# A change to a kernel

A Trainium2 kernel in raw Bass. Each change is traced through the code before it is run; then its result is given, and at the end why.

## The inputs

From the reference program:

~~~python
kernel_name = 'mk_flamingo_gated_d2_seqx_r4_cf8d42'
~~~

The reference program's inputs, by name, type and shape:

~~~text
x: float32 [16, 112, 256]
ctx_1024: float32 [16, 375, 256]
mask_BxS2_bk0: bool [16, 375]
g_xattn: float32 [2]
g_ffn: float32 [2]
L0_xattn_kv_gate: float32 []
L0_xattn_gamma_media: float32 [256]
L0_xattn_beta_media: float32 [256]
L0_xattn_gamma_lat: float32 [256]
L0_xattn_beta_lat: float32 [256]
L0_xattn_Wq: float32 [256, 512]
L0_xattn_Wk: float32 [256, 512]
L0_xattn_Wv: float32 [256, 512]
L0_xattn_Wout: float32 [512, 256]
L0_ffn_gate_w: float32 [8, 256]
L0_ffn_w1: float32 [8, 512, 256]
L0_ffn_w2: float32 [8, 256, 512]
L0_ffn_w3: float32 [8, 512, 256]
L1_xattn_g1: float32 [256]
L1_xattn_b1: float32 [256]
L1_xattn_g2: float32 [256]
L1_xattn_b2: float32 [256]
L1_xattn_Wq: float32 [256, 1024]
L1_xattn_Wkv: float32 [256, 2048]
L1_xattn_Wout: float32 [1024, 256]
L1_ffn_w1: float32 [1024, 256]
L1_ffn_conv_w: float32 [1024, 1, 3]
L1_ffn_conv_b: float32 [1024]
L1_ffn_w2: float32 [256, 1024]
~~~

## The kernel

This version passes the check below. Parts that the changes do not touch are left out, as marked.

~~~python
from contextlib import ExitStack
import concourse.bass as bass
from concourse import mybir
F32 = mybir.dt.float32
F16 = mybir.dt.float16
BF16 = mybir.dt.bfloat16
U8 = mybir.dt.uint8
I32 = mybir.dt.int32
ALU = mybir.AluOpType
ACT = mybir.ActivationFunctionType
AX = mybir.AxisListType
NSEQ, TOK, DIM = 16, 112, 256
CTX = 375
CT, CP = 3, 125
KEYS = TOK + CTX
KW = 488
KB = 2
HD = 64
EXPERTS, EB = 8, 4
FB = 8
CHUNK = 512
WSCALE = 64.0
LN_EPS = 1e-5
MASKED = 1e30
ROUND = 12582912.0
# ... lines 26 to 35 left out
V_GAMMA, V_BETA, V_GLAT, V_BLAT = 0, 2, 4, 6
V_CONVW, V_CONVB = 16, 16 + 3 * FB
NVEC = V_CONVB + FB
V_GATED = NVEC
A_STEPS = 4 * NSEQ
PAIRS = A_STEPS + 8 * NSEQ
FIRST_STEP, LAST_STEP = -9, PAIRS + 21
PT_BUFS = 5
BATCHES = ((0, 6), (6, 16))
# ... lines 45 to 50 stand in the diff
    return 0 if j < A_STEPS else 1
def seq_of(j):
    return j // 4 if j < A_STEPS else (j - A_STEPS) // 8
def seq_of_group(g):
    return g if g < NSEQ else (g - NSEQ) // 2
def start_b(n):
    return A_STEPS + 8 * n
def batch_of(n):
    return 0 if n < BATCHES[0][1] else 1
def routed(b):
    return 4 * (BATCHES[b][1] - 1) + 10
def scatters(b):
    n0, n1 = BATCHES[b]
# ... lines 64 to 66 left out
def tile(b, i):
    return i + (TILES[0] if b else 0)
def micro(j):
    found = [None, None, None]
    for b in range(2):
        i = j - first_tile_step(b)
        if 0 <= i < TILES[b]:
            found[0], found[2] = ("up", b, i, 0), ("up", b, i, 1)
        if 0 <= i - 1 < TILES[b]:
            found[1] = ("down", b, i - 1)
    return found
def slack(g):
# ... lines 79 to 84 stand in the diff
    tasks = []
    for n in range(NSEQ):
        if j == 4 * n + 10 + slack(n):
            tasks.append(("m_gate", n))
        if j == 4 * n + 9 + slack(n):
            tasks.append(("m_turn", n))
    for g in range(PAIRS // 4):
        if j == 4 * g + 6 + slack(g):
            tasks.append(("o_turn", g))
# ... lines 94 to 101 stand in the diff
    if j == WSUM_STEP:
        tasks.append(("wsum", 0))
    return tasks
def late(j):
    tasks = []
    for n in range(NSEQ):
        if j == 4 * n - 8:
            tasks.append(("p_turn", n, 0))
        if j == 4 * n - 7:
# ... lines 111 to 126 stand in the diff
WSUM_STEP = 31
FFN_SUM_STEP, FFN_STEP = 26, 32
L1_STEP = 41
# ... lines 130 to 135 left out
def ordinals():
    x0, x1 = [], []
    for j in range(FIRST_STEP, LAST_STEP + 1):
        if is_pair(j + 2):
            x0.append(("q", j + 2))
        for t in early(j):
            (x0 if t[0] in X0_TASKS else x1).append(t)
# ... lines 143 to 166 left out
def build(nc, x_in, ctx_in, mask_in, weights_in, ffn_in, vectors_in, router_in, gates_in, out):
    with ExitStack() as stack:
# ... lines 169 to 172 left out
        def sem(name):
            return stack.enter_context(nc.semaphore(name))
# ... lines 175 to 179 left out
        xs = [dram(f"moe_rows_{b}", (128 * TILES[b], 2 * DIM), F16) for b in range(2)]
# ... lines 181 to 188 left out
        vec = sb("vectors", [128, NVEC + 2 * KB])
        gates = sb("gates", [128, 5])
        tgate = sb("tanh_gates", [128, 4])
        tgs = sb("tanh_gates_unscaled", [128, 4])
# ... lines 193 to 195 left out
        before = sb("earlier_token", [128, 128], F16)
# ... lines 197 to 209 left out
        X = sb("x", [TOK, NSEQ, DIM])
# ... lines 211 to 225 left out
        ctxb = sb("context", [128, 2, CT, DIM])
# ... lines 227 to 236 left out
        xr = sb("moe_rows", [128, XR_SLOTS, 2 * DIM], F16)
# ... lines 238 to 257 left out
        hacts = [flat[:, 0:FB * TOK].rearrange("p (b t) -> p b t", b=FB) for flat in (late0, ctx_flat)]
        hpads = [late0[:, 896 + 456 * j:896 + 456 * (j + 1)].rearrange("p (b t) -> p b t", b=4)
                 for j in range(2)]
        q2T = ctx_flat[:, 896:896 + 448].bitcast(F16).rearrange("p (k t) -> p k t", k=FB)
        rate = late0[:, 1808:1808 + TOK]
        rate2 = ctx_flat[:, 1344:1344 + TOK]
        fs = late0[0:TOK, 1920:1928]
        xnf = late1[0:TOK, 0:DIM]
        xqh = late1[0:TOK, 256:256 + DIM // 2].bitcast(F16)
        xqT = late1[:, 384:384 + TOK].bitcast(F16).rearrange("p (k t) -> p k t", k=KB)
        side = late1[:, 1024:1024 + 4 * TOK].rearrange("p (m t) -> p m t", m=4)
        yg = late1[0:TOK, 512:512 + 2 * DIM].rearrange("p (a d) -> p a d", a=2)
        bS = [ps("bank_scores_0"), ps("bank_scores_1")]
        bR = [ps(f"bank_ring_{i}") for i in range(RING)]
        bO, bX0, bX1 = ps("bank_out"), ps("bank_x0"), ps("bank_x1")
        bX1h = bX1[:].bitcast(F16)
        pool_own = sem("pool_own")
# ... lines 275 to 281 stand in the diff
        ex_hi, ex_split = sem("ex_hi"), sem("ex_split")
        l1_hi, l1_split = sem("l1_hi"), sem("l1_split")
        ex_stored = [sem("ex_stored_0"), sem("ex_stored_1")]
        wsum_ready, wsum_spread, ffn_rounded = sem("wsum_ready"), sem("wsum_spread"), sem("ffn_rounded")
        rows_zeroed = sem("rows_zeroed")
        stats_ready = {s: sem(f"stats_ready_{s}") for s in "PBMF"}
        rstd_ready = {s: sem(f"rstd_ready_{s}") for s in "PBMF"}
        ctx_normed, lat_normed = sem("ctx_normed"), sem("lat_normed")
        ctx_hi = {0: sem("ctx_hi_A"), 1: sem("ctx_hi_B")}
        ctx_lo = {0: sem("ctx_lo_A"), 1: sem("ctx_lo_B")}
        lat_hi = {0: sem("lat_hi_A"), 1: sem("lat_hi_B")}
# ... lines 293 to 314 left out
        y_stored = [sem("y_stored_0"), sem("y_stored_1")]
        gathered, combined = sem("gathered"), sem("combined")
# ... lines 317 to 322 stand in the diff
            at = (2 * chunk + part) * CHUNK + col
            return W[:, at:at + n]
# ... lines 325 to 341 left out
        def out_chunk(g):
            return L0_O if g < NSEQ else L1_O + 2 * ((g - NSEQ) % 2)
        def latent_vec(c, kb):
            return vec[:, c + kb:c + kb + 1], vec[:, c + KB + kb:c + KB + kb + 1]
        def turns_done(u):
            return 16 * (u // PT_BUFS + 1)
        block = stack.enter_context(nc.Block())
        STEPS = range(FIRST_STEP, LAST_STEP + 8)
# ... lines 350 to 362 stand in the diff
            def load_rows(b, i):
                t = tile(b, i)
                if i == 0:
                    sp.wait_ge(scattered[b], 16 * len(scatters(b)))
                if t >= 2:
                    sp.wait_ge(up_ready, 2 * (t - 2) + 2)
                sp.dma_start_transpose(xT[:, t % 2], xs[b][128 * i:128 * i + 128, :])\
                    .then_inc(xt_loaded[t % 2], 16)
            def load_expert(b, i, part):
                t = tile(b, i)
                if i == 0 and part == 0:
                    sp.wait_ge(slots_ready, b + 1)
                    sp.wait_ge(ex_stored[0], 32 * 4)
                    sp.wait_ge(ex_stored[1], 32 * 4)
                e = sp.value_load(ids[b][0:1, i:i + 1], min_val=0, max_val=EXPERTS - 1)
                if part == 0:
                    if t >= 2:
                        sp.wait_ge(up_ready, 2 * (t - 2) + 2)
                    sp.dma_start(eup[:, t % 2], up_dram[e]).then_inc(up_loaded[t % 2], 16)
                else:
                    if t >= 2:
                        sp.wait_ge(x0_filled, X0_AT[("down",) + ((b, i - 2) if i >= 2 else (0, TILES[0] - 2 + i))])
                    sp.dma_start(edown[:, t % 2], down_dram[e]).then_inc(down_loaded[t % 2], 16)
            def store_result(b, i):
                t = tile(b, i)
                sp.wait_ge(x0_drained, X0_AT[("down", b, i)])
                sp.dma_start(ys[b][128 * i:128 * i + 128, :], yo[:, t % 2]).then_inc(y_stored[t % 2], 16)
            def turn_probs(u):
                if u >= PT_BUFS:
                    sp.wait_ge(values_summed, u - PT_BUFS + 1)
                else:
                    sp.wait_ge(zeros_set, 1)
                sp.wait_ge(probs_split, u + 1)
# ... lines 396 to 398 left out
            for j in STEPS:
                if (j - 3) % 4 == 0 and 0 < (j + 5) // 4 < NSEQ:
                    load_mask(0, (j + 5) // 4)
                for n in range(NSEQ):
                    if j == start_b(n) - 6:
                        load_mask(1, n)
                for b in range(2):
# ... lines 406 to 411 left out
                    if 0 <= i + 1 < TILES[b]:
                        load_rows(b, i + 1)
                    if 2 <= i + 1 < TILES[b]:
                        load_expert(b, i + 1, 0)
# ... lines 416 to 422 stand in the diff
                    for u in (2 * j, 2 * j + 1):
                        turn_probs(u)
                for b in range(2):
                    i = j - first_tile_step(b)
                    if 0 <= i - 1 < TILES[b]:
                        store_result(b, i - 1)
            sp.wait_ge(stored, 16 * NSEQ)
        @block.gpsimd
        def _(pool):
# ... lines 432 to 463 left out
            def rstd(stage, n, cols):
# ... lines 465 to 470 left out
            def split_context(n, kb, layer):
                pool.wait_ge(x1_drained, X1_AT[("p_turn", n, kb)])
                if n == 0 and kb == 0:
                    pool.wait_ge(vectors_loaded, 48)
                c = 8 * layer + kb
                after(pool.tensor_scalar(aff[:, 0:CTX], rawT[:, kb], vec[:, c + V_GAMMA:c + V_GAMMA + 1],
                                         vec[:, c + V_BETA:c + V_BETA + 1], ALU.mult, ALU.add))
                pool.wait_ge(ctx_hi[layer], 2 * n + kb + 1)
                pool.tensor_tensor(kv[layer][:, n % 2, kb, 1, TOK:KEYS], aff[:, 0:CTX],
                                   kv[layer][:, n % 2, kb, 0, TOK:KEYS], ALU.subtract)\
                    .then_inc(ctx_lo[layer], 1)
                pool.wait_ge(ctx_lo[layer], 2 * n + kb + 1)
            def split_latents(layer, n):
                pool.wait_ge(x1_drained, X1_AT[("bp"[layer == 0] + "_lat", n)])
                if layer == 0:
                    places = [(latq[:, n % 2, :, 1], latq[:, n % 2, :, 0], V_GLAT),
                              (kv[0][:, n % 2, :, 1, 0:TOK], kv[0][:, n % 2, :, 0, 0:TOK], V_GATED)]
                    if n == 0:
                        pool.wait_ge(gates_scaled, 1)
                else:
                    places = [(kv[1][:, n % 2, :, 1, 0:TOK], kv[1][:, n % 2, :, 0, 0:TOK], 8 + V_GLAT)]
                for i, (_, _, c) in enumerate(places):
                    for kb in range(KB):
                        scale, shift = latent_vec(c, kb)
                        last = pool.tensor_scalar(affl[:, i, kb], latT[:, kb], scale, shift, ALU.mult, ALU.add)
                after(last)
                pool.wait_ge(lat_hi[layer], n + 1)
                for i, (lo, hi, _) in enumerate(places):
                    last = pool.tensor_tensor(lo, affl[:, i], hi, ALU.subtract)
                after(last)
                a, b = (MASKED, 0.0) if layer == 0 else (-MASKED, MASKED)
                if n >= 2 or layer:
                    used = 2 * (4 * (n - 2) + 4) if layer == 0 else 2 * max(A_STEPS, start_b(n - 1))
                    if layer and n < 2:
                        used = 2 * (A_STEPS - 4 * (1 - n))
                    pool.wait_ge(scores_masked, used)
                pool.wait_ge(mask_loaded, 16 * (layer * NSEQ + n + 1))
                pool.tensor_scalar(mask[:, n % 2, TOK:KEYS], mask8[:], a, b, ALU.mult, ALU.add)\
                    .then_inc(kv_ready[layer], 1)
            def split_row(n):
                pool.wait_ge(row_hi, n + 1)
                slot = n % XR_SLOTS
                pool.tensor_tensor(xr[0:TOK, slot, DIM:2 * DIM], xnm[:], xr[0:TOK, slot, 0:DIM],
                                   ALU.subtract).then_inc(row_ready, 1)
            def split_probs(u):
                pool.wait_ge(probs_ready, u + 1)
                pool.tensor_tensor(PR[:, u % 4, 1, 0:KEYS], S[:, u % 4, 0:KEYS],
                                   PR[:, u % 4, 0, 0:KEYS], ALU.subtract).then_inc(probs_split, 1)
            def split_hidden(b, i, half):
# ... lines 520 to 522 left out
                if t >= 2:
                    pool.wait_ge(x0_filled, X0_AT[("down",) + ((b, i - 2) if i >= 2 else (0, TILES[0] - 2 + i))])
                pool.wait_ge(gated, h + 1)
                after(pool.tensor_copy(aT[:, t % 2, 0, 2 * half:2 * half + 2], f))
                pool.tensor_tensor(aT[:, t % 2, 1, 2 * half:2 * half + 2], f,
                                   aT[:, t % 2, 0, 2 * half:2 * half + 2], ALU.subtract).then_inc(act_split, 1)
# ... lines 529 to 535 stand in the diff
                    xr[0:TOK, n % XR_SLOTS], None).then_inc(scattered[b], 16)
            def gather(n):
                b = batch_of(n)
                if n == 0:
                    pool.wait_ge(l1_split, L1_CHUNKS)
                if n == BATCHES[b][0]:
                    last = tile(b, TILES[b] - 1)
# ... lines 543 to 550 left out
            def conv_sides(n, j):
                pool.wait_ge(conv_begun, 2 * n + j + 1)
                if n or j:
                    pool.wait_ge(conv_done, 2 * n + j)
                for tap in (1, 2):
                    c = V_CONVW + FB * tap + 4 * j
                    w_tap = vec[:, c:c + 4].rearrange("p (m o) -> p m o", o=1).to_broadcast([128, 4, TOK])
                    after(pool.tensor_tensor(side, hpads[j][:, :, tap:tap + TOK], w_tap, ALU.mult))
                    last = pool.tensor_tensor(hacts[n % 2][:, 4 * j:4 * j + 4, :], hacts[n % 2][:, 4 * j:4 * j + 4, :],
                                              side, ALU.add)
                    if tap == 1:
                        after(last)
                last.then_inc(conv_done, 1)
            def f_scale(n, j):
                h = hacts[n % 2][:, 4 * j:4 * j + 4, :]
                pool.wait_ge(x1_drained, X1_AT[("f_rate", n)])
                after(pool.tensor_tensor(h, h, rate2.rearrange("p (o t) -> p o t", o=1).to_broadcast([128, 4, TOK]),
# ... lines 568 to 574 stand in the diff
                    if j == p_step(n, -8, -10):
                        rstd("P", n, CT + 1)
                    if j == 4 * n + 8 + slack(n):
# ... lines 578 to 584 stand in the diff
                        split_row(t[1])
# ... lines 586 to 623 stand in the diff
            def load_raw(r, at, n, src, col):
                act_e.dma_start(raw[:, at, 0:n * CHUNK], src[:, col * CHUNK:(col + n) * CHUNK])\
                    .then_inc(raw_loaded[at], 16)
# ... lines 627 to 629 left out
            act_e.activation(tgate[:], gates[:, 0:4], ACT.Tanh).then_inc(gates_ready, 1)
            def load_context(n):
                if n >= 2:
                    act_e.wait_ge(x1_filled, X1_AT[("p_turn", n - 2, 1)])
                act_e.dma_start(ctxb[0:CP, n % 2], ctx_in[n].rearrange("(t p) d -> p t d", p=CP))\
                    .then_inc(ctx_loaded[n % 2], 16)
# ... lines 636 to 638 left out
            def reload_context(n):
                if n < 2:
                    act_e.wait_ge(spilled[n % 2], 16 * (NSEQ // 2))
                else:
# ... lines 643 to 657 stand in the diff
                    act_e.dma_start(up_dram[e], eup[:, e % 2]).then_inc(ex_stored[e % 2], 16)
                    act_e.dma_start(down_dram[e], edown[:, e % 2]).then_inc(ex_stored[e % 2], 16)
                    if e + 2 < EXPERTS:
# ... lines 661 to 671 left out
            def round_chunk(c):
                if c % 4 == 0:
                    act_e.wait_ge(raw_loaded[c // 4], 16)
                act_e.activation(w(c, 0, 0, CHUNK), raw4(c), ACT.Copy, scale=WSCALE).then_inc(l0_hi, 1)
            def round_expert(c):
# ... lines 677 to 681 left out
                act_e.activation(expert_half(c, 0), expert_raw(c), ACT.Copy, scale=WSCALE).then_inc(ex_hi, 1)
            def round_l1_chunk(c):
                if c % 4 == 0:
                    act_e.wait_ge(raw_loaded[c // 4 % 2], 16 * (7 + c // 8))
                act_e.activation(w(L0_CHUNKS + c, 0, 0, CHUNK), raw4(c), ACT.Copy, scale=WSCALE).then_inc(l1_hi, 1)
# ... lines 687 to 710 left out
            def round_v(j):
# ... lines 712 to 714 left out
                act_e.activation(vN[:, j % 2, 0], bank("v", j)[:].rearrange("p (t d) -> p t d", t=4), ACT.Copy,
                                 scale=1 / WSCALE).then_inc(v_hi, 1)
# ... lines 717 to 723 left out
            def copy_result(b, i):
                t = tile(b, i)
                act_e.wait_ge(x0_filled, X0_AT[("down", b, i)])
                if t >= 2:
                    act_e.wait_ge(y_stored[t % 2], 16 * (t // 2))
                act_e.activation(yo[:, t % 2], bX0[:, 0:DIM], ACT.Copy).then_inc(x0_drained, 1)
            def part(task):
                name, n = task[0], task[1]
                if name == "p_turn":
# ... lines 733 to 736 left out
                    act_e.activation(kv[1][:, n % 2, kb, 0, TOK:KEYS], rawT[:, kb], ACT.Identity,
                                     scale=vec[:, 8 + kb + V_GAMMA:9 + kb + V_GAMMA],
                                     bias=vec[:, 8 + kb + V_BETA:9 + kb + V_BETA]).then_inc(ctx_hi[1], 1)
                elif name == "b_lat":
# ... lines 741 to 743 left out
                    for kb in range(KB):
                        scale, shift = latent_vec(8 + V_GLAT, kb)
                        last = act_e.activation(kv[1][:, n % 2, kb, 0, 0:TOK], latT[:, kb], ACT.Identity,
                                                scale=scale, bias=shift)
                    last.then_inc(lat_hi[1], 1)
                elif name == "o_turn":
                    act_e.wait_ge(x1_filled, X1_AT[task])
                    act_e.activation(oT[:, 0], bX1[:, 0:4 * TOK].rearrange("p (m t) -> p m t", m=4),
                                     ACT.Copy).then_inc(o_hi, 1)
# ... lines 753 to 760 stand in the diff
                elif name == "f_up":
                    conv(n, task[2])
            def round_context(n):
                if n >= 2:
                    act_e.wait_ge(v_ready, 4 * (n - 1))
                for kb in range(KB):
                    act_e.wait_ge(x1_drained, X1_AT[("p_turn", n, kb)])
                    act_e.activation(kv[0][:, n % 2, kb, 0, TOK:KEYS], rawT[:, kb], ACT.Identity,
                                     scale=vec[:, kb + V_GAMMA:kb + V_GAMMA + 1],
                                     bias=vec[:, kb + V_BETA:kb + V_BETA + 1]).then_inc(ctx_hi[0], 1)
            def round_latents(n):
                act_e.wait_ge(x1_drained, X1_AT[("p_lat", n)])
                if n == 0:
                    act_e.wait_ge(gates_scaled, 1)
                for dst, c in ((latq[:, n % 2], V_GLAT), (kv[0][:, n % 2, :, :, 0:TOK], V_GATED)):
                    for kb in range(KB):
                        scale, shift = latent_vec(c, kb)
                        last = act_e.activation(dst[:, kb, 0], latT[:, kb], ACT.Identity, scale=scale, bias=shift)
                last.then_inc(lat_hi[0], 1)
            def conv(n, j):
                act_e.wait_ge(x1_drained, X1_AT[("f_up", n, j)])
                for i in range(4):
                    b = 4 * j + i
                    last = act_e.activation(hacts[n % 2][:, b, :], hpads[j][:, i, 0:TOK], ACT.Identity,
                                            scale=vec[:, V_CONVW + b:V_CONVW + b + 1],
# ... lines 786 to 798 stand in the diff
                if (j + 2) % 4 == 0 and 0 <= (j + 2) // 4 < NSEQ:
                    spill_context((j + 2) // 4)
                for n in range(NSEQ):
# ... lines 802 to 825 left out
                for t in late(j - 1):
                    part(t)
                if halves_in_step(j):
# ... lines 829 to 840 stand in the diff
                    round_l1_chunk(c)
                for b in range(2):
                    if j == routed(b) + 2:
                        act_e.wait_ge(route_shifted, b + 1)
                        nb = BATCHES[b][1] - BATCHES[b][0]
# ... lines 846 to 851 left out
        def _(pe):
            pe.wait_ge(consts_set, 1)
            pe.wait_ge(zeros_set, 1)
# ... lines 855 to 915 left out
            def sum_values(j):
                pe.wait_ge(v_split, j + 1)
                for h in range(2):
# ... lines 919 to 924 left out
                    for t in range(4):
                        for a, b in PASSES:
                            at = TOK * (4 * a + t)
# ... lines 928 to 931 left out
            def up(b, i, half):
# ... lines 933 to 939 left out
                for q in range(4):
                    mat, m = q // 2, 2 * half + q % 2
                    k = 0
                    for kb in range(KB):
                        for a, c in PASSES:
                            at = (2 * (2 * mat + kb) + a) * CHUNK + 128 * m
# ... lines 946 to 949 left out
            def down(b, i):
                t = tile(b, i)
                pe.wait_ge(x0_drained, X0_AT[("down", b, i)] - 1)
# ... lines 953 to 955 left out
                for m in range(EB):
                    for a, c in PASSES:
                        at = (2 * (m // 2) + c) * CHUNK + DIM * (m % 2)
# ... lines 959 to 967 left out
            def part(task):
# ... lines 969 to 1038 left out
                elif name == "f_up":
                    j = task[2]
                    for i in range(4):
                        for kb in range(KB):
# ... lines 1043 to 1046 left out
                elif name == "f_max":
                    j = task[2]
                    pe.wait_ge(ffn_act, 2 * n + j + 1)
                    for i in range(4):
                        last = pe.transpose(bX1[0:TOK, 128 * i:128 * i + 128], hacts[n % 2][:, 4 * j + i, :], idf[:])
                    last.then_inc(x1_filled, 1)
                elif name == "f_rate":
                    pe.wait_ge(rate_ready, n + 1)
                    pe.matmul(bX1[:, 0:TOK], fs[:, 6:7].to_broadcast([TOK, 128]), idf[0:TOK, 0:TOK],
# ... lines 1056 to 1061 stand in the diff
                    last.then_inc(x1_filled, 1)
            for j in STEPS:
                if j == 0:
# ... lines 1065 to 1093 left out
        def _(dve):
            dve.memset(PR[:, :, :, KEYS:512], 0.0)
            for t in PT:
                dve.memset(t[:, 8 * TOK:8 * TOK + 16], 0.0)
# ... lines 1098 to 1111 stand in the diff
                                         ALU.subtract).then_inc(l0_split, 1)
            def split_expert(c):
                dve.wait_ge(ex_hi, c + 1)
                dve.scalar_tensor_tensor(expert_half(c, 1), expert_raw(c), WSCALE, expert_half(c, 0), ALU.mult,
                                         ALU.subtract).then_inc(ex_split, 1)
            def split_l1_chunk(c):
                dve.wait_ge(l1_hi, c + 1)
                dve.scalar_tensor_tensor(w(L0_CHUNKS + c, 1, 0, CHUNK), raw4(c), WSCALE,
                                         w(L0_CHUNKS + c, 0, 0, CHUNK), ALU.mult, ALU.subtract)\
                    .then_inc(l1_split, 1)
            def quantise_ffn_weights(j):
                for c in range(2 * (j - FFN_SUM_STEP), 2 * (j - FFN_SUM_STEP) + 2):
                    if 0 <= c < 8:
                        if c % 4 == 0:
                            dve.wait_ge(raw_loaded[c // 4], 16 * 6)
                        last = dve.tensor_reduce(wabs[:, c:c + 1], raw4(c), AX.X, ALU.add,
# ... lines 1128 to 1133 left out
                if 0 <= i < 8:
                    chunk, at = raw4(i), i * CHUNK
# ... lines 1136 to 1139 left out
                    dve.tensor_scalar(wffn[:, at:at + CHUNK], chunk, 1.0, None, ALU.min).then_inc(ffn_rounded, 1)
# ... lines 1141 to 1149 left out
            def split_q(j):
                dve.wait_ge(q_hi, j + 1)
                dve.scalar_tensor_tensor(qT[:, j % 2, 1, :], bX0[:, 0:TOK], -0.125 / WSCALE, qT[:, j % 2, 0, :],
                                         ALU.mult, ALU.subtract).then_inc(x0_drained, 1)
            def split_k(j):
                dve.wait_ge(k_hi, j + 1)
                dve.scalar_tensor_tensor(kT[:, j % 2, 1, :], bank("k", j)[:, 0:KW], 1 / WSCALE, kT[:, j % 2, 0, :],
                                         ALU.mult, ALU.subtract).then_inc(k_split, 1)
            def split_v(j):
                dve.wait_ge(v_hi, j + 1)
                dve.scalar_tensor_tensor(vN[:, j % 2, 1].rearrange("p t d -> p (t d)"), bank("v", j)[:], 1 / WSCALE,
                                         vN[:, j % 2, 0].rearrange("p t d -> p (t d)"),
                                         ALU.mult, ALU.subtract).then_inc(v_split, 1)
            def norm_out(g):
# ... lines 1164 to 1168 left out
                dve.tensor_tensor(wide[:].rearrange("p (h d) -> p h d", h=8),
                                  bO[0:TOK, :].rearrange("p (h d) -> p h d", h=8),
                                  rinv[:].rearrange("p (h o) -> p h o", o=1).to_broadcast([TOK, 8, HD]),
                                  ALU.mult).then_inc(out_normed, 1)
            def stats(stage, n):
                at = 4 + "MBF".index(stage)
                dve.bn_stats(bn[0:TOK, at, :], X[:, n])
                dve.drain()
                dve.bn_aggr(mv[stage][0:TOK, 0, :], bn[0:TOK, at, :]).then_inc(stats_ready[stage], 1)
            def p_norm_context(n):
                dve.wait_ge(ctx_loaded[n % 2], 16 * (n // 2 + 1))
# ... lines 1180 to 1187 stand in the diff
                    dve.bn_aggr(mv["P"][0:CP, t, :], bn[0:CP, t, :])
                dve.bn_aggr(mv["P"][0:TOK, CT, :], bn[0:TOK, CT, :]).then_inc(stats_ready["P"], 1)
            def p_apply(n):
                dve.wait_ge(rstd_ready["P"], n + 1)
                r = rs["P"]
                for t in range(CT):
                    last = dve.tensor_scalar(ctxb[0:CP, n % 2, t, :], ctxb[0:CP, n % 2, t, :],
                                             mv["P"][0:CP, t, 0:1], r[0:CP, t:t + 1], ALU.subtract, ALU.mult)
                last.then_inc(ctx_normed, 1)
                if n:
                    dve.wait_ge(x1_filled, X1_AT[("p_lat", n - 1)])
                dve.tensor_scalar(xn[:], X[:, n], mv["P"][0:TOK, CT, 0:1], r[0:TOK, CT:CT + 1],
                                  ALU.subtract, ALU.mult).then_inc(lat_normed, 1)
            def apply_x(stage, n, dst):
                dve.wait_ge(rstd_ready[stage], n + 1)
                return dve.tensor_scalar(dst, X[:, n], mv[stage][0:TOK, 0, 0:1], rs[stage][0:TOK, 0:1],
# ... lines 1204 to 1209 left out
            def b_apply(n):
                dve.wait_ge(x1_filled, X1_AT[("b_lat", n - 1) if n else ("p_lat", NSEQ - 1)])
# ... lines 1212 to 1222 left out
            def choose_experts(b, i):
# ... lines 1224 to 1250 left out
                else:
                    dve.tensor_tensor(sel[:, 0:nb], one[0], one[1], ALU.add).then_inc(chosen, 1)
# ... lines 1253 to 1320 left out
            def f_scale_rows(n):
# ... lines 1322 to 1325 left out
                dve.tensor_reduce(fs[:, 0:1], xnf, AX.X, ALU.max, apply_absolute_value=True)
# ... lines 1327 to 1332 left out
                dve.tensor_scalar(fs[:, 1:2], fs[:, 1:2], QMAX, None, ALU.mult)
                dve.drain()
            def f_round_rows(n):
# ... lines 1336 to 1341 stand in the diff
                                         hacts[n % 2][:, 4 * j:4 * j + 4, :], ALU.add, ALU.mult).then_inc(ffn_act, 1)
                dve.drain()
            def part(task):
# ... lines 1345 to 1349 left out
                if name == "p_turn":
# ... lines 1351 to 1355 left out
                elif name in ("p_lat", "b_lat"):
                    layer = int(name == "b_lat")
                    if n or layer:
                        dve.wait_ge(kv_ready[layer if n else 0], n if n else NSEQ)
                    dve.tensor_copy(latT[:], bX1[:, 0:KB * TOK].rearrange("p (k t) -> p k t", k=KB))\
                        .then_inc(x1_drained, 1)
                elif name == "o_turn":
                    dve.wait_ge(o_hi, n + 1)
                    dve.tensor_tensor(oT[:, 1], bX1[:, 0:4 * TOK].rearrange("p (m t) -> p m t", m=4),
                                      oT[:, 0], ALU.subtract).then_inc(x1_drained, 1)
                elif name == "o_proj":
                    i = seq_of_group(n)
                    g = 0 if n < NSEQ else 1
                    dve.scalar_tensor_tensor(X[:, i], bX1[0:TOK, 0:DIM], tgs[0:TOK, g:g + 1], X[:, i],
                                             ALU.mult, ALU.add).then_inc(x1_drained, 1)
# ... lines 1371 to 1385 left out
                elif name == "f_turn":
                    dve.tensor_copy(xqT, bX1h[:, 0:KB * TOK].rearrange("p (k t) -> p k t", k=KB))
                    dve.tensor_copy(rate, bX1[:, 256:256 + TOK]).then_inc(x1_drained, 1)
# ... lines 1389 to 1409 left out
                elif name == "f_rate":
                    dve.tensor_copy(rate2, bX1[:, 0:TOK]).then_inc(x1_drained, 1)
# ... lines 1412 to 1417 left out
            for j in STEPS:
# ... lines 1419 to 1429 left out
                if is_pair(j + 2):
                    split_q(j + 2)
# ... lines 1432 to 1462 stand in the diff
                for c in l1_chunk(j - 1):
                    split_l1_chunk(c)
# ... lines 1465 to 1468 left out
                for n in range(NSEQ):
                    if j == 4 * n + 7 + slack(n):
                        stats("M", n)
# ... lines 1472 to 1489 left out
def kernel(x, ctx_1024, mask_BxS2_bk0, g_xattn, g_ffn, L0_xattn_kv_gate, L0_xattn_gamma_media,
# ... lines 1491 to 1498 left out
    def rows(m):
# ... lines 1500 to 1520 left out
    gates = np.concatenate([arr(g_xattn), arr(g_ffn), arr(L0_xattn_kv_gate).reshape(1)]).reshape(1, 5)
# ... lines 1522 to 1534 left out
~~~

## The check

Each version is built for the chip and then run in the instruction-level simulator with its race detector on. The run must end, and the outputs must be finite and agree with the reference within bounds. A version can fail by a data race, a semaphore race, a deadlock, NaN or inf, wrong values, a read of memory that it has not written, or a refusal by the build. The simulator fills memory that was never written with NaN and refuses most reads of bytes that still belong to an earlier tile. The race detector takes semaphore waits and drains, with what follows from them, as order. Queue order serves between TensorE's matmuls and transposes, except in the row-tile case below; on another engine it does not order a compute instruction's write after an earlier compute instruction's read, whatever the distance. It also counts as data races, when nothing orders them, two engines on one PSUM bank and 32-partition quadrant, reads included; two matmuls from different row tiles of one tiling mode into one bank and quadrant; and two Pool instructions in which different Q7 cores both read or both write the same 16 partitions, the cores being counted from each operand's start partition. A wait on an engine's compute instruction covers its earlier compute instructions. Most reads of SBUF or PSUM bytes last written under another tensor's name are refused, padding included.

## Change 1, to the kernel above

~~~diff
--- before.py
+++ after.py
@@ -45,6 +45,7 @@
 TILES = tuple((2 * TOK * (b - a) + EXPERTS * 127) // 128 for a, b in BATCHES)
 SCATTERS = (3, 4)
 XR_SLOTS = 10
+ZERO_DMAS = sum(-(-t // XR_SLOTS) for t in TILES)
 def is_pair(j):
     return 0 <= j < PAIRS
 def layer_of(j):
@@ -79,6 +80,18 @@
     return 0 if g in (BATCHES[0][1] - 1, BATCHES[1][1] - 1) else 1
 def combine_step(n):
     return start_b(n) - (6 if n in (BATCHES[0][0], BATCHES[1][0]) else 7)
+F_STEPS = {"stats": 13, "rstd": 14, "rows": 15, "round": 16, "turn": 16, "up0": 17, "up1": 18, "sides0": 19,
+           "sides1": 20, "tanh0": 19, "tanh1": 20, "act0": 20, "act1": 21, "max0": 20, "max1": 21, "rate": 22,
+           "scale0": 23, "scale1": 24, "down": 26, "store": 27}
+LAST_HALF = (NSEQ - 1, 1)
+F_QUICK = {"stats": 13, "rstd": 13, "rows": 13, "round": 13, "turn": 13, "up0": 14, "up1": 15, "sides0": 16,
+           "sides1": 17, "tanh0": 16, "tanh1": 17, "act0": 17, "act1": 18, "max0": 17, "max1": 18, "rate": 19,
+           "scale0": 20, "scale1": 21, "down": 22, "store": 23}
+F_MIDDLE = {**F_STEPS, "stats": 13, "rstd": 14, "rows": 14, "round": 15, "turn": 15, "up0": 16, "up1": 17,
+            "sides0": 18, "sides1": 19, "tanh0": 18, "tanh1": 19, "act0": 19, "act1": 20, "max0": 19, "max1": 20,
+            "rate": 22, "scale0": 23, "scale1": 24}
+def f_step(n, name):
+    return start_b(n) + (F_QUICK if n >= NSEQ - 2 else F_MIDDLE if n == NSEQ - 3 else F_STEPS)[name]
 def p_step(n, first, at):
     return max(4 * n + at, first)
 def early(j):
@@ -94,8 +107,10 @@
         if j == 4 * g + 7 + slack(g):
             tasks.append(("o_proj", g))
     for n in range(NSEQ):
-        if j == start_b(n) + 26:
+        if j == f_step(n, "down"):
             tasks.append(("f_down", n))
+        if n == NSEQ - 3 and j == f_step(n, "rate"):
+            tasks.append(("f_rate", n))
     for b in range(2):
         if j == routed(b) + 2:
             tasks.append(("route", b))
@@ -111,16 +126,17 @@
             tasks.append(("p_turn", n, 1))
         if j == 4 * n - 6:
             tasks.append(("p_lat", n))
-        at = j - start_b(n)
-        if at == -5:
+        if j == start_b(n) - 5:
             tasks.append(("b_lat", n))
-        if at == 16:
+        if j == f_step(n, "turn"):
             tasks.append(("f_turn", n))
-        if at in (17, 18):
-            tasks.append(("f_up", n, at - 17))
-        if at in (20, 21):
-            tasks.append(("f_max", n, at - 20))
-        if at == 22:
+        for i in range(2):
+            if j == f_step(n, f"up{i}"):
+                tasks.append(("f_up", n, i))
+        for i in range(2):
+            if j == f_step(n, f"max{i}"):
+                tasks.append(("f_max", n, i))
+        if n != NSEQ - 3 and j == f_step(n, "rate"):
             tasks.append(("f_rate", n))
     return tasks
 EXPERT_STEP = 1
@@ -275,7 +291,7 @@
         consts_set, zeros_set = sem("consts_set"), sem("zeros_set")
         vectors_loaded = sem("vectors_loaded")
         gates_ready, gates_scaled = sem("gates_ready"), sem("gates_scaled")
-        x_loaded, mask_loaded = sem("x_loaded"), sem("mask_loaded")
+        x_loaded, mask_loaded = [sem(f"x_loaded_{i}") for i in range(3)], sem("mask_loaded")
         ctx_loaded = [sem("ctx_loaded_0"), sem("ctx_loaded_1")]
         raw_loaded = [sem("raw_loaded_0"), sem("raw_loaded_1")]
         l0_hi, l0_split = sem("l0_hi"), sem("l0_split")
@@ -317,6 +333,7 @@
         xq_ready = sem("xq_ready")
         conv_begun, conv_done, ffn_tanh, ffn_act = (
             sem("conv_begun"), sem("conv_done"), sem("ffn_tanh"), sem("ffn_act"))
+        conv_last, q2_last = sem("conv_last"), sem("q2_last")
         rate_ready, q2_ready, out_ready, stored = (
             sem("rate_ready"), sem("q2_ready"), sem("out_ready"), sem("stored"))
         def w(chunk, part, col, n):
@@ -350,13 +367,21 @@
         @block.sync
         def _(sp):
             sp.dma_start(ctxb[0:CP, 0], ctx_in[0].rearrange("(t p) d -> p t d", p=CP)).then_inc(ctx_loaded[0], 16)
-            sp.dma_start(X[:, 0], x_in[0]).then_inc(x_loaded, 16)
+            sp.dma_start(X[:, 0], x_in[0]).then_inc(x_loaded[0], 16)
             sp.dma_start(vec[:, 0:NVEC], vectors_in).then_inc(vectors_loaded, 16)
             sp.dma_start(gates[:], gates_in.to_broadcast([128, 5])).then_inc(vectors_loaded, 16)
             sp.dma_start(router[:], router_in).then_inc(vectors_loaded, 16)
             sp.dma_start(mask8[:], mask_in[0].to_broadcast([TOK, CTX])).then_inc(mask_loaded, 16)
-            sp.wait_ge(x_loaded, 16)
-            sp.dma_start(X[:, 1:NSEQ], x_in[1:NSEQ].rearrange("n t d -> t n d")).then_inc(x_loaded, 16)
+            sp.dma_start(ctxb[0:CP, 1], ctx_in[1].rearrange("(t p) d -> p t d", p=CP)).then_inc(ctx_loaded[1], 16)
+            sp.dma_start(X[:, 1], x_in[1]).then_inc(x_loaded[1], 16)
+            sp.dma_start(X[:, 2:NSEQ], x_in[2:NSEQ].rearrange("n t d -> t n d")).then_inc(x_loaded[2], 16)
+            sp.wait_ge(zeros_set, 1)
+            for b in range(2):
+                rows = xs[b].rearrange("(p t) c -> p (t c)", p=128)
+                for at in range(0, TILES[b] * 2 * DIM, XR_SLOTS * 2 * DIM):
+                    n = min(XR_SLOTS * 2 * DIM, TILES[b] * 2 * DIM - at)
+                    sp.dma_start(rows[:, at:at + n], xr[:].rearrange("p s c -> p (s c)")[:, 0:n])\
+                        .then_inc(rows_zeroed, 16)
             def load_mask(layer, n):
                 sp.wait_ge(kv_ready[layer if n else 0], n if n or not layer else NSEQ)
                 sp.dma_start(mask8[:], mask_in[n].to_broadcast([TOK, CTX])).then_inc(mask_loaded, 16)
@@ -416,7 +441,7 @@
                     if 2 <= i < TILES[b]:
                         load_expert(b, i, 1)
                 for n in range(NSEQ):
-                    if j == start_b(n) + 27:
+                    if j == f_step(n, "store"):
                         sp.wait_ge(out_ready, n + 1)
                         sp.dma_start(out[n], X[:, n]).then_inc(stored, 16)
                 if is_pair(j):
@@ -529,7 +554,7 @@
             def scatter(b, n, k):
                 if (n, k) == scatters(b)[0]:
                     pool.wait_ge(slots_ready, b + 1)
-                    pool.wait_ge(rows_zeroed, 32)
+                    pool.wait_ge(rows_zeroed, 16 * ZERO_DMAS)
                 pool.wait_ge(row_ready, n + 1)
                 pool.indirect_dma_start(
                     xs[b], bass.IndirectOffsetOnAxis(ap=idx[:, k, n:n + 1], axis=0),
@@ -568,7 +593,8 @@
                                          ALU.mult))
                 after(pool.tensor_scalar(h, h, ROUND, None, ALU.add))
             def f_round(n):
-                pool.tensor_scalar(q2T, hacts[n % 2], ROUND, None, ALU.subtract).then_inc(q2_ready, 1)
+                m = slice(0, FB if n < NSEQ - 1 else FB // 2)
+                pool.tensor_scalar(q2T[:, m], hacts[n % 2][:, m], ROUND, None, ALU.subtract).then_inc(q2_ready, 1)
             pool.wait_ge(zeros_set, 1)
             for j in STEPS:
                 for n in range(NSEQ):
@@ -578,7 +604,7 @@
                         rstd("M", n, 1)
                     if j == start_b(n) - 5:
                         rstd("B", n, 1)
-                    if j == start_b(n) + 14:
+                    if j == f_step(n, "rstd"):
                         rstd("F", n, 1)
                 for t in early(j - 1):
                     if t[0] == "m_turn":
@@ -586,38 +612,45 @@
                 m = micro(j - 1)[2]
                 if m:
                     split_hidden(m[1], m[2], m[3])
-                if (j + 3) % 4 == 0 and 0 <= (j + 3) // 4 < NSEQ:
+                if (j + 4) % 4 == 0 and 0 < (j + 4) // 4 < NSEQ:
+                    split_context((j + 4) // 4, 0, 0)
+                if j == -5:
+                    split_context(0, 0, 0)
+                    split_context(0, 1, 0)
+                    split_latents(0, 0)
+                    split_context(0, 0, 1)
+                    split_context(0, 1, 1)
+                if (j + 3) % 4 == 0 and 0 < (j + 3) // 4 < NSEQ:
                     split_latents(0, (j + 3) // 4)
                 for t in late(j - 2):
-                    if t[0] == "p_turn":
+                    if t[0] == "p_turn" and t[1]:
                         split_context(t[1], t[2], 1)
                     if t[0] == "b_lat":
                         split_latents(1, t[1])
                 for n in range(NSEQ):
-                    at = j - start_b(n)
-                    if at in (19, 20):
-                        conv_sides(n, at - 19)
-                    if at in (23, 24):
-                        f_scale(n, at - 23)
-                    if at == 24:
-                        f_round(n)
+                    for i in range(2):
+                        if (n, i) != LAST_HALF and j == f_step(n, f"sides{i}"):
+                            conv_sides(n, i)
+                    for i in range(2):
+                        if (n, i) != LAST_HALF and j == f_step(n, f"scale{i}"):
+                            f_scale(n, i)
+                            if i == 1 or n == NSEQ - 1:
+                                f_round(n)
                 if is_pair(j):
                     split_probs(2 * j)
                 m = micro(j)[0]
                 if m:
                     split_hidden(m[1], m[2], m[3])
-                if (j + 4) % 4 == 0 and 0 <= (j + 4) // 4 < NSEQ:
-                    split_context((j + 4) // 4, 0, 0)
+                if (j + 4) % 4 == 0 and 0 < (j + 4) // 4 < NSEQ:
+                    split_context((j + 4) // 4, 1, 0)
                 if is_pair(j):
                     split_probs(2 * j + 1)
-                if (j + 4) % 4 == 0 and 0 <= (j + 4) // 4 < NSEQ:
-                    split_context((j + 4) // 4, 1, 0)
                 for b in range(2):
                     first = SCATTERS[b] * (j - routed(b) - 3)
                     for n, k in scatters(b)[max(first, 0):max(first + SCATTERS[b], 0)]:
                         scatter(b, n, k)
                 for n in range(NSEQ):
-                    if j == combine_step(n) - 1:
+                    if j == combine_step(n) - (1 if n in (BATCHES[0][0], BATCHES[1][0]) else 2):
                         gather(n)
         @block.scalar
         def _(act_e):
@@ -643,15 +676,10 @@
                     act_e.wait_ge(v_ready, start_b(n - 1))
                 act_e.dma_start(kv[1][:, n % 2, :, :, TOK:KEYS], kv_dram[n]).then_inc(kvb_loaded[n % 2], 16)
             def load_weights(j):
-                if j == 0:
+                if j == -3:
                     act_e.wait_ge(l0_split, L0_CHUNKS)
                     load_raw(2, 0, 6, weights_in, L0_CHUNKS)
                     load_raw(3, 1, 6, weights_in, L0_CHUNKS + MOE_CHUNKS)
-                    act_e.wait_ge(zeros_set, 1)
-                    for b in range(2):
-                        act_e.dma_start(xs[b].rearrange("(t p) c -> p t c", p=128),
-                                        xr[:, XR_SLOTS - 1:XR_SLOTS, :].to_broadcast([128, TILES[b], 2 * DIM]))\
-                            .then_inc(rows_zeroed, 16)
                 e = (j - 1 - EXPERT_STEP) // 3 - 1
                 if (j - 1 - EXPERT_STEP) % 3 == 0 and 0 <= e < EXPERTS:
                     act_e.wait_ge(ex_split, MOE_CHUNKS * (e + 1))
@@ -753,8 +781,8 @@
                 elif name == "m_turn":
                     slot = n % XR_SLOTS
                     act_e.wait_ge(m_normed, n + 1)
-                    if n == XR_SLOTS - 1:
-                        act_e.wait_ge(rows_zeroed, 32)
+                    if n == 0:
+                        act_e.wait_ge(rows_zeroed, 16 * ZERO_DMAS)
                     if n >= XR_SLOTS:
                         act_e.wait_ge(scattered[0], 16 * len(scatters(0)))
                     act_e.activation(xr[0:TOK, slot, 0:DIM], xnm[:], ACT.Copy).then_inc(row_hi, 1)
@@ -786,13 +814,14 @@
                                             bias=vec[:, V_CONVB + b:V_CONVB + b + 1])
                 last.then_inc(conv_begun, 1)
             def conv_tanh(n, j):
-                act_e.wait_ge(conv_done, 2 * n + j + 1)
+                if (n, j) == LAST_HALF:
+                    act_e.wait_ge(conv_last, 1)
+                else:
+                    act_e.wait_ge(conv_done, 2 * n + j + 1)
                 act_e.activation(hpads[j][:, :, 1:TOK + 1], hacts[n % 2][:, 4 * j:4 * j + 4, :], ACT.Tanh, scale=0.5)\
                     .then_inc(ffn_tanh, 1)
             act_e.wait_ge(zeros_set, 1)
             for j in STEPS:
-                if j == FIRST_STEP:
-                    load_context(1)
                 for n in range(2, NSEQ):
                     if j == max(4 * n - 14, FIRST_STEP + 1):
                         load_context(n)
@@ -829,12 +858,14 @@
                     round_v(j)
                 if m[1]:
                     copy_result(m[1][1], m[1][2])
+                if (j + 5) % 4 == 0 and 0 <= (j + 5) // 4 < NSEQ:
+                    round_context((j + 5) // 4)
                 if (j + 4) % 4 == 0 and 0 <= (j + 4) // 4 < NSEQ:
-                    round_context((j + 4) // 4)
                     round_latents((j + 4) // 4)
                 for n in range(NSEQ):
-                    if j - start_b(n) in (19, 20):
-                        conv_tanh(n, j - start_b(n) - 19)
+                    for i in range(2):
+                        if j == f_step(n, f"tanh{i}"):
+                            conv_tanh(n, i)
                 for c in expert_chunks(j):
                     round_expert(c)
                 for c in l1_chunk(j):
@@ -1056,6 +1087,8 @@
                               start=True, stop=True).then_inc(x1_filled, 1)
                 elif name == "f_down":
                     pe.wait_ge(q2_ready, n + 1)
+                    if n == NSEQ - 1:
+                        pe.wait_ge(q2_last, 1)
                     for b in range(FB):
                         last = pe.matmul(bX1[0:TOK, 0:DIM], q2T[:, b, :], w_down[:, b, :],
                                          start=b == 0, stop=b == FB - 1)
@@ -1098,14 +1131,15 @@
             for t in (kv[0], kv[1]):
                 for i in range(2):
                     dve.memset(t[:, i, :, :, KEYS:512], 0.0)
-            dve.memset(xr[:, XR_SLOTS - 1], 0.0)
+            dve.memset(xr[:], 0.0)
             dve.memset(mask[:, :, 0:TOK], 0.0).then_inc(zeros_set, 1)
-            dve.wait_ge(gates_ready, 1)
             dve.wait_ge(consts_set, 1)
-            dve.tensor_scalar(tgs[:], tgate[:], 1 / WSCALE, None, ALU.mult)
-            dve.tensor_scalar(vec[:, V_GATED:V_GATED + 2 * KB], vec[:, V_GLAT:V_GLAT + 2 * KB], gates[:, 4:5],
-                              None, ALU.mult).then_inc(gates_scaled, 1)
-            dve.drain()
+            def scale_gates():
+                dve.wait_ge(gates_ready, 1)
+                dve.tensor_scalar(tgs[:], tgate[:], 1 / WSCALE, None, ALU.mult)
+                dve.tensor_scalar(vec[:, V_GATED:V_GATED + 2 * KB], vec[:, V_GLAT:V_GLAT + 2 * KB], gates[:, 4:5],
+                                  None, ALU.mult).then_inc(gates_scaled, 1)
+                dve.drain()
             def split_chunk(c):
                 dve.wait_ge(l0_hi, c + 1)
                 dve.scalar_tensor_tensor(w(c, 1, 0, CHUNK), raw4(c), WSCALE, w(c, 0, 0, CHUNK), ALU.mult,
@@ -1180,8 +1214,8 @@
                 for t in range(CT):
                     dve.bn_stats(bn[0:CP, t, :], ctxb[0:CP, n % 2, t, :])
             def p_norm_rest(n):
-                if n < 2:
-                    dve.wait_ge(x_loaded, 16 * (n + 1))
+                if n < 3:
+                    dve.wait_ge(x_loaded[n], 16)
                 dve.bn_stats(bn[0:TOK, CT, :], X[:, n])
                 dve.drain()
                 for t in range(CT):
@@ -1336,6 +1370,24 @@
                 dve.tensor_scalar(xnf, xnf, fs[:, 1:2], ROUND, ALU.mult, ALU.add)
                 dve.drain()
                 dve.tensor_scalar(xqh, xnf, ROUND, None, ALU.subtract).then_inc(xq_ready, 1)
+            def conv_sides(n, j):
+                dve.wait_ge(conv_begun, 2 * n + j + 1)
+                for tap in (1, 2):
+                    if tap == 2:
+                        dve.drain()
+                    for i in range(4):
+                        b = 4 * j + i
+                        c = V_CONVW + FB * tap + b
+                        last = dve.scalar_tensor_tensor(hacts[n % 2][:, b, :], hpads[j][:, i, tap:tap + TOK],
+                                                        vec[:, c:c + 1], hacts[n % 2][:, b, :], ALU.mult, ALU.add)
+                last.then_inc(conv_last, 1)
+            def f_scale(n, j):
+                h = hacts[n % 2][:, 4 * j:4 * j + 4, :]
+                dve.tensor_tensor(h, h, rate2.rearrange("p (o t) -> p o t", o=1).to_broadcast([128, 4, TOK]), ALU.mult)
+                dve.drain()
+                dve.tensor_scalar(h, h, ROUND, None, ALU.add)
+                dve.drain()
+                dve.tensor_scalar(q2T[:, 4 * j:4 * j + 4], h, ROUND, None, ALU.subtract).then_inc(q2_last, 1)
             def f_act(n, j):
                 dve.wait_ge(ffn_tanh, 2 * n + j + 1)
                 dve.scalar_tensor_tensor(hacts[n % 2][:, 4 * j:4 * j + 4, :], hpads[j][:, :, 1:TOK + 1], 1.0,
@@ -1432,31 +1484,38 @@
                 if is_pair(j - 1) and not halves_in_step(j - 1):
                     split_v(j - 1)
                 for n in range(NSEQ):
+                    if j == p_step(n, -8, -9):
+                        p_apply(n)
+                if j == -8:
+                    scale_gates()
+                for n in range(NSEQ):
                     if j == p_step(n, -9, -12):
                         p_norm_context(n)
                     if j == p_step(n, -9, -11):
                         p_norm_rest(n)
-                    if j == p_step(n, -8, -9):
-                        p_apply(n)
-                if -9 <= j < -7:
-                    for c in range(4 * (j + 9), 4 * (j + 10)):
+                if -6 <= j < -4:
+                    for c in range(4 * (j + 6), 4 * (j + 7)):
                         split_chunk(c)
                 for n in range(NSEQ):
-                    at = j - start_b(n)
                     if j == combine_step(n):
                         combine(n)
-                    if at == -6:
+                    if j == start_b(n) - 6:
                         stats("B", n)
-                    if at == -5:
+                    if j == start_b(n) - 5:
                         b_apply(n)
-                    if at == 13:
+                    if j == f_step(n, "stats"):
                         stats("F", n)
-                    if at == 15:
+                    if j == f_step(n, "rows"):
                         f_scale_rows(n)
-                    if at == 16:
+                    if j == f_step(n, "round"):
                         f_round_rows(n)
-                    if at in (20, 21):
-                        f_act(n, at - 20)
+                    if (n, 1) == LAST_HALF and j == f_step(n, "sides1"):
+                        conv_sides(n, 1)
+                    for i in range(2):
+                        if j == f_step(n, f"act{i}"):
+                            f_act(n, i)
+                    if (n, 1) == LAST_HALF and j == f_step(n, "scale0"):
+                        f_scale(n, 1)
                 for c in expert_chunks(j - 1):
                     split_expert(c)
                 quantise_ffn_weights(j)
~~~

### Trace

1. Hunks in order.
- ZERO_DMAS: new count for `rows_zeroed`.
- F_STEPS, F_QUICK, F_MIDDLE: FFN steps, changed for sequences 13 to 15. `f_rate` of 13 moves to `early`.
- `x_loaded` becomes three semaphores. `conv_last` and `q2_last` are new.
- SP: loads ctxb[1], X[1], X[2:], and zeroes xs from xr.
- Pool: halves of `f_round`, context and latents of sequence 0 at j=-5, gather one step earlier except for the first sequence of each batch.
- ACT: raw reload at j=-3, `round_context` one step earlier, `conv_tanh` on `conv_last`.
- PE: `f_down` also waits `q2_last`.
- DVE: full xr memset, `scale_gates` at -8, split_chunk at -6 and -5, its own `conv_sides` and `f_scale` for (15, 1).

2. Zeroing count. TILES are 2360//128 = 18 and 3256//128 = 25. ZERO_DMAS is 2+3 = 5. The SP widths 9216 and 12800 in strides of 5120 give 2 and 3 DMAs, hence 80. Both `rows_zeroed` waits ask for 80, the full total, so partial DMA increments cannot satisfy them.

3. Can xr change under those DMAs? SP waits `zeros_set`, whose increment is on a later DVE memset than `dve.memset(xr[:], 0.0)`. ACT's first xr write, m_turn 0, waits for 80; Pool's follows `row_hi`. Closed.

4. X loads. `dve.wait_ge(x_loaded[n], 16)` for n = 0, 1, 2 covers X[0], X[1] and X[2:]. One DMA stands behind each semaphore. ctxb[1] moves to SP on `ctx_loaded[1]`; the next load there, n=3, first waits for PE's p_turn of sequence 1. Ordered.

5. DVE prologue. `p_apply(0)` at -8 waits `rstd_ready["P"]`, produced by Pool at -8 from stats at -9. `scale_gates` follows, needs only ACT's initial tanh, and feeds `gates_scaled`, awaited by ACT at -4 and Pool at -5. No cycle. `p_norm_rest(1)` at -7 overwrites mv after a drain, so the read by `p_apply(0)` is ordered.

6. Raw reload. ACT at -3 waits `l0_split` for L0_CHUNKS; DVE splits chunks 0-3 at -6 and 4-7 at -5. The printed DVE work before those steps does not need ACT step -3. Rounding placement is left out.

7. Context at j=-5. Pool takes layer 0, latents, then layer 1. `ctx_hi[0]` comes from ACT at -5, `lat_hi[0]` from ACT at -4, `ctx_hi[1]` from ACT at -7 and -6. Each context split ends with a `ctx_lo` wait, and the latents' reads of aff are followed by `after(last)`, so aff is safe. Does DVE's p_turn(1, kb) wait for the layer-1 reads of rawT, now the last ones? Its waits are left out, so this stays open. For n >= 2, `round_context` at 4n-5 waits `v_ready` 4(n-1), i.e. pair 4n-5, whose `round_v` stands earlier in that ACT step when it is due there. No cycle appears.

8. FFN timing. Sequence 13 starts at 168: rows 182, max1 188, rate 190, scale 191/192, down 194. Sequence 14 starts at 176: rows 189, rate 195, scale 196/197, down 198. Sequence 15 starts at 184: rows 197, rate 203, scale0 204, down 206. Can q2T or rate2 of n+1 overwrite n? PE's f_down(n) precedes f_rate(n+1) (194 before 195, 198 before 203), and Pool and DVE follow f_rate through `x1_filled` or `x1_drained`. Ordered. Rows(14) at 189 precede f_rate(13) at 190, which reads fs[:, 6:7]. The printed row writes are columns 0 and 1; the rest are left out.

9. The last half, convolution. ACT's `conv(15, 1)` waits the DVE drain of f_up and raises `conv_begun` to 32. DVE waits 32, runs tap 1, drains, runs tap 2, and increments `conv_last`. ACT's tanh waits `conv_last` before overwriting hpads[1]; `f_act` waits `ffn_tanh`. Pool ends at `conv_done` 31, and ACT asks it for no more than 31. Operands are SBUF and start at partition 0. Sound.

10. The last half, scaling. At 204 DVE runs
`dve.tensor_tensor(h, h, rate2.rearrange(...)...)`.
rate2 was written by DVE in f_rate:
`dve.tensor_copy(rate2, bX1[:, 0:TOK]).then_inc(x1_drained, 1)`.
Pool's version opens with `pool.wait_ge(x1_drained, X1_AT[("f_rate", n)])`; the DVE version has no wait and no drain before its first instruction. h itself is covered: `f_act` ends with `dve.drain()`.

11. Does anything between copy and read order them? f_rate(15) is late task 203, drained at the end of step 203 or the start of 204. Pairs end at 191, so split_q, split_k and split_v are absent. stats, rows, conv_sides and f_act of 15 lie at 197 to 202. None of the printed DVE work supplies a drain or wait there. The Trainium skill's VectorE page says that the pipeline flush after each op does not make a same-engine read-after-write safe, and that a semaphore is needed (one intervening op also removed the stale read). The drains inside `f_scale` come after the read. A drain inside the left-out end of `part` would close this, but the f_rate branch as printed has none.

12. Remaining. `f_round(15)` writes q2T blocks 0-3 on Pool, DVE writes 4-7, and PE waits `q2_ready` 16 and `q2_last` 1. Gather uses yg, disjoint from xnf; its reuse wait is left out. `f_rate` of 13 is in `early` only, so it has a single ordinal.

13. Weighing. The counts and handovers across engines hold. The unordered DVE read of rate2 after the DVE copy is present on every schedule and is the likeliest failure; the hidden rawT wait is a second, lesser risk of the same kind. The expectation is a data race report, softened by the unprinted lines of `part`.

Verdict before the run: it fails with a data race (chance of passing: 41 in 100).

### Result

The version passed the check. It also gave the right result on a Trainium2 chip.

## Why change 1 passed

A near version produced NaN or inf:

~~~text
NonfiniteError: moe_rows_0 has 46080 nan elements, 70.3125%
~~~

From that version to this one (the hunks that bear on the fault; 3 others are left out):

~~~diff
--- before.py
+++ after.py
@@ -46,4 +46,5 @@
 SCATTERS = (3, 4)
 XR_SLOTS = 10
+ZERO_DMAS = sum(-(-t // XR_SLOTS) for t in TILES)
 def is_pair(j):
     return 0 <= j < PAIRS
@@ -294,4 +300,5 @@
         ex_stored = [sem("ex_stored_0"), sem("ex_stored_1")]
         wsum_ready, wsum_spread, ffn_rounded = sem("wsum_ready"), sem("wsum_spread"), sem("ffn_rounded")
+        rows_zeroed = sem("rows_zeroed")
         stats_ready = {s: sem(f"stats_ready_{s}") for s in "PBMF"}
         rstd_ready = {s: sem(f"rstd_ready_{s}") for s in "PBMF"}
@@ -369,4 +376,11 @@
             sp.dma_start(X[:, 1], x_in[1]).then_inc(x_loaded[1], 16)
             sp.dma_start(X[:, 2:NSEQ], x_in[2:NSEQ].rearrange("n t d -> t n d")).then_inc(x_loaded[2], 16)
+            sp.wait_ge(zeros_set, 1)
+            for b in range(2):
+                rows = xs[b].rearrange("(p t) c -> p (t c)", p=128)
+                for at in range(0, TILES[b] * 2 * DIM, XR_SLOTS * 2 * DIM):
+                    n = min(XR_SLOTS * 2 * DIM, TILES[b] * 2 * DIM - at)
+                    sp.dma_start(rows[:, at:at + n], xr[:].rearrange("p s c -> p (s c)")[:, 0:n])\
+                        .then_inc(rows_zeroed, 16)
             def load_mask(layer, n):
                 sp.wait_ge(kv_ready[layer if n else 0], n if n or not layer else NSEQ)
@@ -541,4 +555,5 @@
                 if (n, k) == scatters(b)[0]:
                     pool.wait_ge(slots_ready, b + 1)
+                    pool.wait_ge(rows_zeroed, 16 * ZERO_DMAS)
                 pool.wait_ge(row_ready, n + 1)
                 pool.indirect_dma_start(
@@ -767,4 +782,6 @@
                     slot = n % XR_SLOTS
                     act_e.wait_ge(m_normed, n + 1)
+                    if n == 0:
+                        act_e.wait_ge(rows_zeroed, 16 * ZERO_DMAS)
                     if n >= XR_SLOTS:
                         act_e.wait_ge(scattered[0], 16 * len(scatters(0)))
@@ -1115,4 +1132,5 @@
                 for i in range(2):
                     dve.memset(t[:, i, :, :, KEYS:512], 0.0)
+            dve.memset(xr[:], 0.0)
             dve.memset(mask[:, :, 0:TOK], 0.0).then_inc(zeros_set, 1)
             dve.wait_ge(consts_set, 1)
~~~

The pass depends on every row of `xs` being written before `load_rows` transposes whole 128-row blocks, although `scatter` writes only routed rows. The padding rows come from `dve.memset(xr[:], 0.0)` and SP's zeroing loop. TILES are 18 and 25, so the DMAs number 2 + 3 = 5. Both consumers wait for `16 * ZERO_DMAS` = 80: Pool before a batch's first scatter, ACT before the first `row_hi` write into xr. The row loads then wait on `scattered[b]`, so zeros and rows have both landed.

The near version lacks the memset, the zeroing DMAs, `rows_zeroed` and both waits. Its message counts 46080 NaN as 70.3125%, hence 65536 elements, exactly one 128 x 512 block of `moe_rows_0`. 46080 / 512 is 90 rows never written, against 38 scattered. The message names the tensor; it does not say which block's load met it. The rule is the checker's: memory never written holds NaN. Three other hunks are left out, as not bearing on the fault. No chip result is given for the near version.

The trace in hindsight. Step 13 and the verdict went wrong. Steps 10 and 11 rightly found no drain or wait printed between `dve.tensor_copy(rate2, bX1[:, 0:TOK])` and DVE's `f_scale`, and step 11 allowed for one in the left-out lines; step 13 took the pair as unordered and made it the likeliest failure. The run showed no race there. The printed kernel has the same shape in a passing place: `o_proj` writes `X[:, i]` on DVE, and `stats("M", n)`, due at the same `4 * n + 7 + slack(n)`, opens with `dve.bn_stats(bn[0:TOK, at, :], X[:, n])` and shows no wait. Either something after a DVE task orders it (likely, as the code drains elsewhere), or the checker accepts it; no message says which. The comparison should have lowered the suspicion. The VectorE warning about read-after-write remains true.

Steps 2 and 3 closed the zeroing rightly: 18, 25, 5 and 80 recount. They did not say why the zeros matter, namely that the load takes padding rows too. The steps in 8 also recount.

To carry over. When the zero fill of a scatter target is rebuilt, count the fill DMAs against the wait and check that they cover the padding rows a whole-block load reads. Before forecasting a same-engine race, look for the same write-then-read pair in the printed passing code.
